# A change to a kernel

A Trainium2 kernel in raw Bass. Each change is traced through the code before it is run; then its result is given, and at the end why.

## The inputs

From the reference program:

~~~python
kernel_name = 'mk_gnn_resnorm_d1_gnn_r8_258065'
_drawn_inputs = setup_inputs
def setup_inputs(seed: int=0):
    np.random.seed(seed)
    _w = jnp.asarray
    def _rec_inputs():
        import jax
        import jax.numpy as jnp
        _gk = jax.random.key(seed)
        x = -0.0003713 + 1 * jax.random.normal(jax.random.fold_in(_gk, 1), (6250, 256), jnp.float32)
        src = jax.random.randint(jax.random.fold_in(_gk, 2), (100000,), 0, 6250, jnp.int32)
        dst = jax.random.randint(jax.random.fold_in(_gk, 3), (100000,), 0, 6250, jnp.int32)
        _o = jnp.argsort(dst, stable=True)
        src = src[_o]
        dst = dst[_o]
        edge_type_5 = jax.random.randint(jax.random.fold_in(_gk, 12), (100000,), 0, 5, jnp.int32)
        return (x, src, dst, edge_type_5)
    x, src, dst, edge_type_5 = _rec_inputs()
    def _L0_gnn_setup():
        import jax, jax.numpy as jnp
        import numpy as np
        N = 6250
        E = 100000
        IN = 256
        HEADS = 4
        OUT = 64
        R = 5
        HD = HEADS * OUT
        key = jax.random.key(seed)
        ks = jax.random.split(key, 10)
        x = jax.random.normal(ks[0], (N, IN), jnp.float32)
        src = jax.random.randint(ks[1], (E,), 0, N, jnp.int32)
        dst = jax.random.randint(ks[2], (E,), 0, N, jnp.int32)
        edge_index = jnp.stack([src, dst])
        edge_type = jax.random.randint(ks[3], (E,), 0, R, jnp.int32)
        wlim = float(np.sqrt(6.0 / (IN + HD)))
        blim = float(1.0 / np.sqrt(IN))
        Wq = jax.random.uniform(ks[4], (R, IN, HD), jnp.float32, -wlim, wlim)
        Wk = jax.random.uniform(ks[5], (R, IN, HD), jnp.float32, -wlim, wlim)
        Wv = jax.random.uniform(ks[6], (R, IN, HD), jnp.float32, -wlim, wlim)
        bq = jax.random.uniform(ks[7], (R, HD), jnp.float32, -blim, blim)
        bk = jax.random.uniform(ks[8], (R, HD), jnp.float32, -blim, blim)
        bv = jax.random.uniform(ks[9], (R, HD), jnp.float32, -blim, blim)
        bias = jnp.zeros((HD,), jnp.float32)
        return {'x': x, 'edge_index': edge_index, 'edge_type': edge_type, 'Wq': Wq, 'bq': bq, 'Wk': Wk, 'bk': bk, 'Wv': Wv, 'bv': bv, 'bias': bias}
    _L0_gnn_all = _L0_gnn_setup()
    _L0_gnn_in = {k: v for k, v in _L0_gnn_all.items() if k in ('Wq', 'bq', 'Wk', 'bk', 'Wv', 'bv', 'bias')}
    del _L0_gnn_all
    return {'x': x, 'src': src, 'dst': dst, 'edge_type_5': edge_type_5, 'L0_gnn_Wq': _L0_gnn_in['Wq'], 'L0_gnn_bq': _L0_gnn_in['bq'], 'L0_gnn_Wk': _L0_gnn_in['Wk'], 'L0_gnn_bk': _L0_gnn_in['bk'], 'L0_gnn_Wv': _L0_gnn_in['Wv'], 'L0_gnn_bv': _L0_gnn_in['bv'], 'L0_gnn_bias': _L0_gnn_in['bias']}
def setup_inputs(seed=0):
    import zlib
    import numpy as np
    out = dict(_drawn_inputs(seed))
    spreads = {'L0_gnn_bias': (0.0, 0.1)}
    factors = {'L0_gnn_bq': 3.653, 'L0_gnn_bk': 8.0}
    for name, (base, spread) in spreads.items():
        noise = np.random.default_rng([zlib.crc32(name.encode()), seed]).standard_normal(out[name].shape)
        drawn = base * np.exp(spread * noise) if base else spread * noise
        out[name] = jnp.asarray(drawn.astype(out[name].dtype))
    for name, factor in factors.items():
        out[name] = (out[name] * factor).astype(out[name].dtype)
    return out
~~~

## The kernel

This version passes the check below. Parts that the changes do not touch are left out, as marked.

~~~python
from contextlib import ExitStack
import concourse.bass as bass
from concourse import mybir
P = 128
# ... lines 5 to 11 stand in the diff
    D = C // H
    E = src.shape[0]
    KC = C // P
    NT = -(-N // P)
# ... lines 16 to 19 left out
    UNITS = 3 * R
    QC = -(-R // 2)
    NOQ = NT * QC
    NO = NOQ + NT * R
    CH = 2 * C
    SRCS = 8192
    F = 1024
    FH = F // P
# ... lines 28 to 32 left out
    HI = 8192
    DUMMY = R * SRCS
    G = 32
    NCK = -(-(E + P * NT) // (P * G))
    TT = NCK * G
    USED = -(-(E + P * NT) // P)
    SB = 4
# ... lines 40 to 60 stand in the diff
    def add_layer(kind, dist):
        nonlocal cur
        NET.append((kind, dist, 0, cur))
        NET.append((kind, dist, 1, cur))
        cur = 1 - cur
# ... lines 66 to 69 left out
    for k in range(11, 18):
# ... lines 71 to 73 left out
        cur = 1 - cur
# ... lines 75 to 77 left out
        cur = 1 - cur
# ... lines 79 to 83 left out
    turn_at = {}
    pe_at, sort_at, ahead, seen = 9.0, 0.0, 0, 0
    OS = None
    for o in range(NO):
        pe_at += (3.7, 3.5, 1.9)[o % QC] if o < NOQ else 2.6
        if ahead < len(TURNS):
            entry, kind, _ = TURNS[ahead]
            if pe_at >= sort_at + entry - seen - 1.5:
                turn_at[o] = ahead
                turned = max(pe_at, sort_at + entry - seen) + 2
                pe_at = turned
# ... lines 95 to 103 stand in the diff
    with ctx:
        def sb(name, shape, dt=f32):
            return ctx.enter_context(nc.sbuf_tensor(name, shape, dt))
        def sem(name):
            return ctx.enter_context(nc.semaphore(name))
# ... lines 109 to 116 stand in the diff
        nrel = sb("nrel", [P, TT])
        XF = sb("XF", [P, NCK, P + 1], bf16)
        PEN = sb("PEN", [P, P + 1], bf16)
        anyc = sb("anyc", [P, NCK, 4])
# ... lines 121 to 126 left out
        region = sb("region", [P, REGION])
        top = 0
        def cut(words):
            nonlocal top
            top += words
            assert top <= REGION, top
            return region[:, top - words:top]
        w_sb = cut(KC * UNITS * C).rearrange("p (k u c) -> p k u c", k=KC, c=C)
        b_sb = cut(2 * R * C)
        b3 = cut(R * C // 2)[0:3].bitcast(bf16)
        XS = 4
        x_sb = cut(XS * C).rearrange("p (s c) -> p s c", s=XS)
        stage_q = cut(2 * R * C).rearrange("p (s w) -> p s w", s=2)
        PQ = 14
        pq = cut(PQ * C).rearrange("p (s c) -> p s c", s=PQ)
        stage = cut(2 * 2 * R * C).rearrange("p (s w) -> p s w", s=2)
        bq_sb = stage[:, 1, 0:R * C]
        keys = [cut(F), cut(F)]
        lof, real, segi_w, is_head, is_tail = cut(TT), cut(TT), cut(TT), cut(TT), cut(TT)
        segi = segi_w.bitcast(i32)
# ... lines 147 to 149 left out
        part_i = cut(2).bitcast(i32)
# ... lines 151 to 154 left out
        iota_i = cut(W).bitcast(i32)
        by_head = cut(2 * P).rearrange("p (s n) -> p s n", s=2)
        bias_in, bias_r = cut(C)[0:R], cut(C)[0:R]
# ... lines 158 to 174 stand in the diff
        S_sb = cut(P)
        ends = cut(2 * P).rearrange("p (d n) -> p d n", d=2)
        M_sb, x_ex, D_sb = cut(P), cut(P), cut(P)
        full, d_sb, al = ends, x_ex, S_sb
        alT = cut(H * G).rearrange("p (h g) -> p h g", h=H)
        edge_rows = cut(4 * (P + 1))[0:1]
        rows = edge_rows.rearrange("p (d n) -> p d n", d=4)[:, :, 1:P + 1]
# ... lines 182 to 192 stand in the diff
        segc = cut(1)
        eq, pn = cut(64), cut(64)
        mk = cut(H * 64).rearrange("p (h n) -> p h n", h=H)
# ... lines 196 to 201 left out
        bank = [sums[:, i, :] for i in range(4)]
        pairs = ctx.enter_context(nc.psum_tensor("pairs", [P, 2, 512], f32))
        bank += [pairs[:, i, :] for i in range(2)]
        bank += [ctx.enter_context(nc.psum_tensor(f"bank{i}", [P, 512], f32)) for i in (6, 7)]
        qk = pairs.rearrange("p b (i w) -> p (b i) w", w=C)
# ... lines 207 to 210 left out
        s_w = [sem(f"s_w{r}") for r in range(R)]
        s_wq = sem("s_wq")
        s_b, s_bq = sem("s_b"), sem("s_bq")
        s_bin, s_split, s_b3 = sem("s_bias_in"), sem("s_bias_split"), sem("s_bias_rows")
        s_bias = sem("s_bias")
# ... lines 216 to 222 stand in the diff
        s_qout = [sem("s_qout0"), sem("s_qout1")]
        s_dve = sem("s_dve")
        s_sort, s_turn, s_back = sem("s_sort"), sem("s_turn"), sem("s_back")
# ... lines 226 to 234 stand in the diff
                                                    sem("s_aT"), sem("s_alT"))
        s_oh = sem("s_oh")
        s_pay, s_agg, s_acc, s_rec, s_recc = sem("s_pay"), sem("s_agg"), sem("s_acc"), sem("s_rec"), sem("s_recc")
# ... lines 238 to 244 left out
        class Chain:
            def __init__(self, eng, sem):
                self.eng, self.sem, self.n = eng, sem, 0
            def go(self, ins):
                self.n += 1
                ins.then_inc(self.sem, 1)
# ... lines 251 to 255 left out
        def chunk(o):
# ... lines 257 to 259 left out
            return (o - NOQ) // R, (o - NOQ) % R * CH, CH
        def wait_evicted(eng, o):
            if o < OA:
                eng.wait_ge(s_evA, o + 1)
# ... lines 264 to 280 stand in the diff
            assert NT % 4 == 1
            k = min(4, NT - 4 * g)
# ... lines 283 to 287 left out
        def _(pool):
            c = Chain(pool, s_pool)
            def diagonal(t, base, step):
                c(nc.gpsimd.memset(t[:], 0.0))
                c(nc.gpsimd.affine_select(out=t[:], in_=t[:], compare_op=ALU.not_equal, fill=1.0,
                                          base=base, pattern=[[step, P]], channel_multiplier=1))
            diagonal(ident, 0, -1)
            c(nc.gpsimd.iota(part_i[:, 0:1], [[1, 1]], base=0, channel_multiplier=1))
            c(nc.gpsimd.iota(dum_i[:], [[1, DUM]], base=0, channel_multiplier=DUM))
            for a in range(7):
# ... lines 298 to 303 stand in the diff
            diagonal(shiftm, 1, -1)
            diagonal(wrapm, 1 - P, -P)
# ... lines 306 to 309 left out
            c(nc.gpsimd.tensor_tensor(bias_r[:], bias_in[:], bias_hi[:], ALU.subtract))
# ... lines 311 to 349 stand in the diff
                pool.wait_ge(s_xf[t % XQ], 16 * (t // XQ + 1) + (16 if t == NT - 1 else 0))
                nc.gpsimd.tensor_tensor(xf[0:n, t % XQ, :], xf[0:n, t % XQ, :], bias_sb[0:n, :], ALU.add
                                        ).then_inc(s_xb, 1)
        @block.sync
        def _(sp):
            def load_x(t):
                n = nodes(t)
                sp.dma_start(x_sb[0:n, t % XS, :], x[t * P:t * P + n, :]).then_inc(s_x[t % XS], 16)
            load_x(0)
            sp.wait_ge(s_blank, 3)
            for a, v in ((src_i, src), (typ_i, etype), (dst_i, dst)):
                rows_in = v.rearrange("(p t) -> p t", t=T)
                for lo, hi in ((0, 112), (112, FULL)):
                    sp.dma_start(a[lo:hi, :], rows_in[lo:hi, :]).then_inc(s_edges, 16)
            for t in range(1, XS):
                load_x(t)
# ... lines 366 to 372 stand in the diff
            for q in range(R):
# ... lines 374 to 381 stand in the diff
                    load_x(t + XS)
                wait_evicted(sp, QC * (t + 1) - 1)
                for lo, hi in parts(t):
# ... lines 385 to 402 stand in the diff
                    sp.dma_start(xf[lo:hi, t % XQ, :], x[t * P + lo:t * P + hi, :]).then_inc(s_xf[t % XQ], 16)
            for t in range(XQ):
                load_xf(t)
            for u in range(NT + 4):
                if u + XQ < NT:
                    sp.wait_ge(s_y, u + 1)
                    load_xf(u + XQ)
                t = u - 4
                if t >= 0:
                    sp.wait_ge(s_o, t + 1)
# ... lines 413 to 417 left out
        def _(pe):
            pe.wait_ge(s_const, 1)
            def turn_x(t):
# ... lines 421 to 424 left out
                for k in range(KC):
                    done = nc.tensor.transpose(bank[4][:, k * P:k * P + n], x_sb[0:n, t % XS, k * P:(k + 1) * P],
                                               ident[0:n, 0:n])
                done.then_inc(s_xT, 1)
            def turn_keys(m):
                entry, kind, b = TURNS[m]
                pe.wait_ge(s_sort, entry)
                if m >= 2 and kind == "toT":
                    pe.wait_ge(s_back, m // 2)
                for half in (1, 0) if kind == "toR" else (0, 1):
                    for f in range(4):
                        fh = 4 * half + f
# ... lines 437 to 442 stand in the diff
                nc.tensor.matmul(bank[6][:, 0:TT - 512], sel0[:], nodef[:, 512:TT], start=True, stop=True)
                for u, (who, whose, first) in enumerate(((sel0, segp[:, 1:], 0), (selL, segp[:, 1:], G - 1),
                                                         (sel0, nodef, 0), (selL, nodef, G - 1))):
                    done = nc.tensor.matmul(bank[7][:, u * NCK:(u + 1) * NCK], who[:], whose[:, first:TT:G],
                                            start=True, stop=True)
                done.then_inc(s_cast, 1)
            def shift_rows():
                pe.wait_ge(s_castc, 1)
                for b, lo, hi in ((5, 0, 512), (6, 512, TT)):
                    nc.tensor.matmul(bank[b][:, 0:hi - lo], shiftm[:], segp[:, lo + 1:hi + 1], start=True, stop=False)
                    done = nc.tensor.matmul(bank[b][:, 0:hi - lo], wrapm[:], segp[:, lo:hi], start=False, stop=True)
# ... lines 454 to 464 left out
            for o in range(NO):
# ... lines 466 to 478 left out
                for k in range(KC):
                    done = nc.tensor.matmul(bank[o % 4][0:n, 0:w], acc[:, k, t * P:t * P + n],
                                            w_sb[:, k, :, :].rearrange("p u c -> p (u c)")[:, c0:c0 + w],
                                            start=(k == 0 and o >= OA), stop=(k == KC - 1))
                done.then_inc(s_proj, 1)
                if o < NOQ and o % QC == 0 and t + 1 < NT:
# ... lines 485 to 490 stand in the diff
                    shift_rows()
                if Z + 13 <= o < Z + 13 + NCK:
                    turn_same(o - Z - 13)
            def turn_rows(c, m):
                pe.wait_ge(s_ends, 2 * c + m + 1)
                for u, col in enumerate((ends[:, 0, P - 1:P], ends[:, 1, 0:1],
                                         anyc[:, c, 2 - 2 * m:3 - 2 * m], anyc[:, c, 3 - 2 * m:4 - 2 * m])):
                    done = nc.tensor.transpose(bank[7][0:1, u * P:(u + 1) * P], col, ident[:])
                done.then_inc(s_rowT, 1)
# ... lines 500 to 509 left out
            def weights_b(s):
# ... lines 511 to 519 left out
                if k == 3:
                    pe.wait_ge(s_al, c + 1)
                    nc.tensor.transpose(bank[6][:, P:2 * P], al[:], ident[:]).then_inc(s_aT, 1)
            def aggregate(q, tiles):
                if tiles[0] == 0:
                    pe.wait_ge(s_pay, q + 1)
                    pe.wait_ge(s_oh, q + 1)
                    if q > 0:
                        pe.wait_ge(s_acc, SB * q)
# ... lines 529 to 540 stand in the diff
                weights_b(s)
                if 0 <= q < NSB:
                    aggregate(q, (2, 3))
            pe.wait_ge(s_acc, TT)
            pe.wait_ge(s_recc, NCK)
            for u, t in enumerate((recM, recD, recS)):
                done = nc.tensor.transpose(bank[6][0:64, u * P:(u + 1) * P], t[:].rearrange("p s c -> p (s c)"), ident[:])
            done.then_inc(s_r1, 1)
            pe.wait_ge(s_r2, 1)
            for h in range(H):
                done = nc.tensor.transpose(bank[7][0:64, h * 64:(h + 1) * 64],
# ... lines 552 to 566 left out
            for t in range(NT):
# ... lines 568 to 571 left out
                for half in range(2):
                    done = nc.tensor.matmul(y[0:n, half * P:(half + 1) * P], acc[:, half, t * P:t * P + n], ident[:],
                                            start=True, stop=True)
                done.then_inc(s_yp, 1)
        @block.scalar
        def _(act):
            act.dma_start(bias_in[:], bq[:, :]).then_inc(s_bin, 16)
# ... lines 579 to 586 stand in the diff
                nc.scalar.copy(acc[:, :, t * P:t * P + n],
                               bank[4][:, 0:C].rearrange("p (k n) -> p k n", k=KC)[:, :, 0:n]).then_inc(s_xTc, 1)
            def evict(o):
                t, c0, w = chunk(o)
                n = nodes(t)
                if o < NOQ and o % QC == 0 and t >= 2:
                    act.wait_ge(s_qout[t % 2], 16 * (t // 2))
                if o >= NOQ and (o - NOQ) % R == 0 and t >= 2:
                    act.wait_ge(s_kvout[t % 2], 16 * (t // 2))
# ... lines 596 to 598 left out
            def store_kv(t):
                last = NOQ + R * (t + 1) - 1
# ... lines 601 to 654 left out
            def weights_b(s):
                c, k = piece(s)
                if k == 0:
                    act.wait_ge(s_ST, c + 1)
                    nc.scalar.copy(S_sb[:], bank[6][:, 0:P]).then_inc(s_S, 1)
# ... lines 660 to 663 left out
                if k == 3:
                    act.wait_ge(s_D, c + 1)
# ... lines 666 to 695 stand in the diff
                if 0 <= q < NSB:
# ... lines 697 to 708 left out
            for g in range((NT + 3) // 4):
                n, lo, k = group(g)
# ... lines 711 to 716 left out
        def _(dve):
# ... lines 718 to 721 left out
            first = keys[0].bitcast(u16).rearrange("p (f z) -> p f z", z=2)
# ... lines 723 to 729 left out
            c.go(nc.vector.tensor_scalar(first[:, T:T + DUM, 1], dum_i[:], float(HI), None, ALU.add))
            c(nc.vector.tensor_scalar(part_i[:, 1:2], part_i[:, 0:1], 1, None, ALU.bitwise_and))
# ... lines 732 to 737 stand in the diff
            c(nc.vector.tensor_scalar(first[:, 0:T, 1], dst_i[:], float(HI), None, ALU.add))
            c(nc.vector.tensor_scalar(keys[1][:], keys[0][:], odd[:, 0:1], None, ALU.mult))
            def sort_entry(e):
                kind, v, half, b = NET[e]
                if half == 0 and kind in ("flip", "half"):
                    dve.wait_ge(s_sort, e)
# ... lines 744 to 756 left out
                else:
# ... lines 758 to 760 left out
                    if kind == "sign":
                        nc.vector.tensor_tensor(keys[1 - b].rearrange("p (f n) -> p f n", n=P)[:, 4 * half:4 * half + 4, :],
                                                ps, signs[:, v, :].unsqueeze(1).broadcast_to([P, 4, P]), ALU.mult
                                                ).then_inc(s_sort, 1)
                    else:
                        nc.vector.tensor_copy(cT.rearrange("e (p f) -> e f p", f=FH)[:, 4 * half:4 * half + 4, :], ps
                                              ).then_inc(s_sort, 1)
            def indices(step):
                two = cT.bitcast(u16).rearrange("p (f z) -> p f z", z=2)
                if step == 0:
                    dve.wait_ge(s_sort, len(NET))
# ... lines 772 to 782 stand in the diff
                    c.go(nc.vector.tensor_copy(segp[:, 1:TT + 1], segi[:]))
                    c(nc.vector.tensor_scalar(segi[:], segi[:], 7, None, ALU.bitwise_and))
# ... lines 785 to 791 left out
                if step == 4:
                    nc.vector.tensor_scalar(nodef[:], nodef[:], float(P * NT), None, ALU.min).then_inc(s_node, 1)
# ... lines 794 to 843 left out
                if step == 15 + NCK:
                    dve.wait_ge(s_X, NCK)
                    c.go(nc.vector.tensor_reduce(anyc[:, :, 0], XF[:, :, 0:P], AX.X, ALU.min))
# ... lines 847 to 854 stand in the diff
            dve.wait_ge(s_bq, 16 * R)
            for o in range(OS, NO):
                t, c0, w = chunk(o)
                n = nodes(t)
                if OA <= o < NOQ:
                    if o % QC == 0:
                        dve.wait_ge(s_qout[t % 2], 16 * (t // 2))
                    dve.wait_ge(s_proj, o + 1)
                    q0 = c0 - 2 * R * C
                    nc.vector.tensor_tensor(stage_q[0:n, t % 2, q0:q0 + w], bank[o % 4][0:n, 0:w],
                                            bq_sb[0:n, q0:q0 + w], ALU.add).then_inc(s_evD, 1)
                if o >= NOQ:
# ... lines 867 to 869 left out
                    nc.vector.tensor_tensor(stage[0:n, t % 2, c0:c0 + w], bank[o % 4][0:n, 0:w],
                                            b_sb[0:n, c0:c0 + w], ALU.add).then_inc(s_evD, 1)
                if o >= Z + 4:
                    indices(o - Z)
            dve.wait_ge(s_proj, NO)
            dve.wait_ge(s_evA, OA)
            dve.wait_ge(s_evD, NO - OA)
            dve.wait_ge(s_kvout[0], 16 * (NT // 2 + 2 * R))
            dve.wait_ge(s_kvout[1], 16 * (NT // 2))
            dve.wait_ge(s_qout[0], 16 * (NT // 2 + 2))
            dve.wait_ge(s_qout[1], 16 * (NT // 2))
# ... lines 881 to 893 stand in the diff
                                                    op[0], op[1])
# ... lines 895 to 933 left out
            def accumulate(q):
# ... lines 935 to 945 left out
                nc.vector.tensor_reduce(recP[:, q % PERC, :].rearrange("p (h r) -> p h r", h=2),
                                        sums[:, :, 0:2 * W].rearrange("p i (h n) -> p h n i", h=2)[:, :, P:W, :],
                                        AX.X, ALU.add).then_inc(s_rec, 1)
# ... lines 949 to 954 left out
            for s in range(NSB + LAG):
# ... lines 956 to 961 stand in the diff
                if q > 0:
# ... lines 963 to 966 left out
            dve.wait_ge(s_agg, TT)
# ... lines 968 to 1057 left out
~~~

## The check

Each version is built for the chip and then run in the instruction-level simulator with its race detector on. The run must end, and the outputs must be finite and agree with the reference within bounds. A version can fail by a data race, a semaphore race, a deadlock, NaN or inf, wrong values, a read of memory that it has not written, or a refusal by the build. The simulator fills memory that was never written with NaN and refuses most reads of bytes that still belong to an earlier tile. The race detector takes semaphore waits and drains, with what follows from them, as order. Queue order serves between TensorE's matmuls and transposes, except in the row-tile case below; on another engine it does not order a compute instruction's write after an earlier compute instruction's read, whatever the distance. It also counts as data races, when nothing orders them, two engines on one PSUM bank and 32-partition quadrant, reads included; two matmuls from different row tiles of one tiling mode into one bank and quadrant; and two Pool instructions in which different Q7 cores both read or both write the same 16 partitions, the cores being counted from each operand's start partition. A wait on an engine's compute instruction covers its earlier compute instructions. Most reads of SBUF or PSUM bytes last written under another tensor's name are refused, padding included.

## Change 1, to the kernel above

~~~diff
--- before.py
+++ after.py
@@ -5,7 +5,7 @@
 def gnn_kernel(nc, x, src, dst, etype, Wq, bq, Wk, bk, Wv, bv, bias, out):
     f32, i32, u16, bf16 = mybir.dt.float32, mybir.dt.int32, mybir.dt.uint16, mybir.dt.bfloat16
     ALU, ACT, AX = mybir.AluOpType, mybir.ActivationFunctionType, mybir.AxisListType
-    DVE = mybir.EngineType.DVE
+    DVE, SPE = mybir.EngineType.DVE, mybir.EngineType.SP
     N, C = x.shape
     R = Wq.shape[0]
     H = 4
@@ -40,21 +40,30 @@
     NSB = TT // SB
     PERC = G // SB
     LAG = 12
-    KS = 14
+    KL = 5
+    KS = 19
+    KSTEP = next(k for k in range(1, KS) if k * KL % KS == 1)
     QS = 3
     W = P + 2
     ACCW = P * NT
     N0MAX = P * (NT - 1)
-    AHEAD = [SB if s < 12 else (2, 2, 1, 2, 2)[s % 5] for s in range(NSB)]
-    PRE = [s * SB + i for s in range(NSB) for i in range(AHEAD[s])]
-    NPRE = len(PRE)
-    assert TT - SB < USED and max(PRE) < TT - SB + AHEAD[NSB - 1] <= USED
+    assert TT - SB < USED <= TT
+    RB = 32
+    ROWS = -(-USED // FH)
+    BLK = -(-(N * R + ROWS + ROWS * (RB - 1)) // (RB * P))
+    NQ = BLK * RB
     EASE = 72
+    assert F % RB == 0 and FH * P == F
     kv_tab = nc.dram_tensor("kv_tab", (R * N, 2 * C), f32).ap()
-    q_tab = nc.dram_tensor("q_tab", (N * R, C), f32).ap()
-    q_pre = nc.dram_tensor("q_pre", (NPRE * P, C), f32).ap()
+    q_tab = nc.dram_tensor("q_tab", (N * 8, C), f32).ap()
+    q_seg = nc.dram_tensor("q_seg", (NQ * P, C), f32).ap()
+    seg_tab = nc.dram_tensor("seg_tab", (P * F // RB, RB), i32).ap()
+    rel_tab = nc.dram_tensor("rel_tab", (P, F), bf16).ap()
+    base_tab = nc.dram_tensor("base_tab", (P, FH), i32).ap()
     kv_rows = kv_tab.rearrange("(r n) c -> n r c", n=N)
-    q_rows = q_tab.rearrange("(n r) c -> n r c", r=R)
+    q_rows = q_tab.rearrange("(n r) c -> n r c", r=8)[:, 0:R, :]
+    q_seg_rows = q_seg.rearrange("(b q i) c -> b i q c", q=P, i=RB)
+    rel_rows = rel_tab.rearrange("p f -> (p f)")
     NET = []
     TURNS = []
     cur = 1
@@ -95,9 +104,11 @@
                 sort_at = turned
                 seen = entry
                 ahead += 1
-        elif OS is None and pe_at >= sort_at + 22:
+        elif OS is None and pe_at >= sort_at + 100:
             OS = o
     OA = QC * (OS // QC + 1)
+    OP = OS - 3
+    assert OP not in turn_at and OP > max(turn_at)
     Z = NOQ - 3
     assert OS < OA < NOQ and Z + 15 + NCK + 4 < NO, Z
     ctx = ExitStack()
@@ -109,8 +120,9 @@
         ident = sb("ident", [P, P])
         iota_f = sb("iota_f", [P, W])
         eps_t = sb("eps_t", [P, 1])
+        part_f = sb("part_f", [P, 1])
         kvidx = sb("kvidx", [P, TT], i32)
-        qidx = sb("qidx", [P, TT], i32)
+        base_row = sb("base_row", [1, TT], i32)
         n0i = sb("n0i", [1, TT], i32)
         reci = sb("reci", [1, 2 * NCK], i32)
         same = sb("same", [P, NCK - 1])
@@ -158,17 +170,28 @@
         bias_hi, bias_mid, bias_lo = (cut(C // 2)[0:R].bitcast(bf16) for _ in range(3))
         ones3 = cut(P // 2)[0:3].bitcast(bf16)
         by_head_next = cut(2 * P)[0:1].rearrange("p (s n) -> p s n", s=2)
+        seg_list, blk_i = cut(NQ).bitcast(i32), cut(BLK).bitcast(i32)
         cT = keys[1 - cur]
         other = keys[cur]
         nodef = other[:, 0:TT]
         XT = bits_i.rearrange("p k n -> p (k n)").bitcast(f32)[:, 0:TT + 1]
         n0f = signs.rearrange("p k n -> p (k n)")[0:1, 0:TT]
-        ones = ident
+        pqf, st0, st1 = pq.rearrange("p s c -> p (s c)"), stage[:, 0, :], stage[:, 1, R * C:2 * R * C]
+        rk, word, place = keys[cur], pqf[:, 0:F].bitcast(i32), pqf[:, F:2 * F].bitcast(i32)
+        rel_b, base_i = pqf[:, 2 * F:2 * F + F // 2].bitcast(bf16), pqf[:, 5 * F // 2:5 * F // 2 + FH].bitcast(i32)
+        seg_r, first_r, cum = st0[:, 0:F].bitcast(i32), st0[:, F:2 * F], st1[:, 0:F]
+        moved = first_r.bitcast(i32)
+        tri, base_l = st0[:, 2 * F:2 * F + P], st0[:, 2 * F + P:2 * F + P + FH]
+        nblk, b32 = st0[:, 2 * F + 2 * P:2 * F + 2 * P + 1], st0[:, 2 * F + 2 * P + 1:2 * F + 2 * P + 2]
+        cmp32 = st0[:, 2 * F + 2 * P + 8:2 * F + 2 * P + 8 + RB]
+        below = st0[:, 0:BLK * P].rearrange("p (b n) -> p b n", b=BLK)
+        bval, bcnt, bmax = (pqf[:, 3 * F + 16 * u:3 * F + 16 * u + BLK] for u in range(3))
         top = 0
-        ring = cut(KS * SB * 2 * C).rearrange("p (s i w) -> p s i w", s=KS, i=SB)
-        FIRST = KC * UNITS * C // (SB * 2 * C)
-        assert all(AHEAD[s] == SB for s in range(FIRST))
-        qring = cut(QS * SB * C).rearrange("p (s i w) -> p s i w", s=QS, i=SB)
+        RING = SB * KS * C
+        ring_v = cut(RING + C)
+        ring_k = ring_v[:, C:C + RING].rearrange("p (i l c) -> p i l c", i=SB, l=KS)
+        ring_row = ring_v
+        ring_v = ring_v[:, 0:RING].rearrange("p (i l c) -> p i l c", i=SB, l=KS)
         oneh = cut(2 * SB * W).rearrange("p (s i n) -> p s i n", s=2, i=SB)
         recP = cut(PERC * 4).rearrange("p (s w) -> p s w", s=PERC)
         sc = cut(2 * H * G).rearrange("p (s h g) -> p s h g", s=2, h=H)
@@ -182,11 +205,16 @@
         cfw, cbw = edge_rows[:, 0:P + 1], edge_rows[:, P + 2:2 * P + 3]
         car = cut(2)
         XQ = 8
-        early = (NSB - KS) % KS
-        assert early + 1 < KS
-        top = early * SB * 2 * C
+        late = top
+        qring = cut(QS * SB * C).rearrange("p (s i w) -> p s i w", s=QS, i=SB)
+        bcr = cut(QS * SB * P // 2).bitcast(bf16).rearrange("p (s w) -> p s w", s=QS)
+        oht = cut(2 * SB * P).rearrange("p (s w) -> p s w", s=2)
+        prod = cut(SB * C).rearrange("p (i w) -> p i w", i=SB)
+        top = late
         xf = cut(XQ * C).rearrange("p (s c) -> p s c", s=XQ)
         bias_sb = cut(C)
+        assert top <= late + QS * SB * C
+        top = late + QS * SB * C + QS * SB * P // 2 + 2 * SB * P + SB * C
         of = cut(8 * C).rearrange("p (s c) -> p s c", s=8)
         ys = cut(8 * C).rearrange("p (s c) -> p s c", s=8)
         M4, D4, w4, dw4, rd4, wn4, mg4, d4 = cut(H), cut(H), cut(H), cut(H), cut(H), cut(H), cut(H), cut(H)
@@ -216,7 +244,8 @@
         s_x = [sem(f"s_x{i}") for i in range(XS)]
         s_xT, s_xTc = sem("s_xT"), sem("s_xTc")
         s_proj, s_evA, s_evD = sem("s_proj"), sem("s_evicted_act"), sem("s_evicted_dve")
-        s_qready = sem("s_qready")
+        s_ranks, s_nblk, s_prefix, s_blocks = sem("s_ranks"), sem("s_nblk"), sem("s_prefix"), sem("s_blocks")
+        s_tabs, s_list, s_base = sem("s_tabs"), sem("s_list"), sem("s_base_row")
         s_pq = [sem(f"s_pq{i}") for i in range(PQ)]
         s_pqout = [sem(f"s_pqout{i}") for i in range(PQ)]
         s_kvout = [sem("s_kvout0"), sem("s_kvout1")]
@@ -226,9 +255,10 @@
         s_node, s_cast, s_castc, s_shift, s_XT, s_rep, s_XR, s_X = (sem("s_node"), sem("s_cast"), sem("s_castc"),
                                                               sem("s_shift"), sem("s_XT"), sem("s_rep"), sem("s_XR"), sem("s_X"))
         s_ready = sem("s_ready")
-        s_got = [sem(f"s_got{i}") for i in range(KS)]
+        s_got = [sem(f"s_got{i}") for i in range(KL)]
         s_gotq = [sem(f"s_gotq{i}") for i in range(QS)]
-        s_lift, s_sc = sem("s_lifted"), sem("s_sc")
+        s_rel = [sem(f"s_rel{i}") for i in range(QS)]
+        s_oht, s_lift, s_mul, s_sc = sem("s_oht"), sem("s_lifted"), sem("s_mul"), sem("s_sc")
         s_ST, s_S, s_ends, s_rowT, s_row, s_cr, s_carT, s_car = (
             sem("s_ST"), sem("s_S"), sem("s_ends"), sem("s_rowT"), sem("s_row"), sem("s_cr"), sem("s_carT"), sem("s_car"))
         s_M, s_d, s_exp, s_D, s_al, s_aT, s_alT = (sem("s_M"), sem("s_d"), sem("s_exp"), sem("s_D"), sem("s_al"),
@@ -264,17 +294,18 @@
             else:
                 eng.wait_ge(s_evD, o - OA + 1)
         def gathered(s):
-            last = 2 * (TT - USED) if s == NSB - 1 else 0
-            return 16 * (sum(2 * SB - n for n in AHEAD[s % KS:s + 1:KS]) - last)
+            return 16 * SB * (s // KL + 1) - (16 * (TT - USED) if s == NSB - 1 else 0)
+        def spot(s):
+            return KSTEP * s % KS
         def piece(s):
             c, k = (s + 1) // PERC - 1, (s + 1) % PERC
             return (c, k) if 0 <= c < NCK else (0, PERC)
         def done_chunks(j):
-            done = (j - EASE) * (NO - NOQ) // NPRE
+            done = (j - EASE) * (NO - NOQ) // NQ
             return NOQ - OA + done if done > 0 else 0
         def wait_pq_out(eng):
             for i in range(PQ):
-                eng.wait_ge(s_pqout[i], 16 * len(range(i, NPRE, PQ)))
+                eng.wait_ge(s_pqout[i], 16 * len(range(i, NQ, PQ)))
         def nodes(t):
             return P if t < NT - 1 else LASTN
         def group(g):
@@ -298,6 +329,7 @@
                 c(nc.gpsimd.iota(bits_i[:, a, :], [[0, P >> (a + 1)], [-2, 2], [0, 1 << a]], base=1,
                                  channel_multiplier=0))
             c(nc.gpsimd.iota(bits_i[:, 7, :], [[0, P]], base=1, channel_multiplier=0))
+            c(nc.gpsimd.iota(place[:], [[1, F]], base=1, channel_multiplier=0))
             nc.gpsimd.iota(iota_i[:], [[1, W]], base=0, channel_multiplier=0).then_inc(s_const, 1)
             diagonal(sel0, 0, 0)
             diagonal(selL, 1 - P, 0)
@@ -311,39 +343,42 @@
             c(nc.gpsimd.tensor_copy(bias_mid[:], bias_r[:]))
             c(nc.gpsimd.tensor_tensor(bias_r[:], bias_r[:], bias_mid[:], ALU.subtract))
             nc.gpsimd.tensor_copy(bias_lo[:], bias_r[:]).then_inc(s_split, 1)
-            pool.wait_ge(s_qready, 1)
-            for j in range(NPRE):
+            pool.wait_ge(s_ranks, 1)
+            pool.dma_start(rel_tab[:, :], rel_b[:]).then_inc(s_tabs, 16)
+            pool.wait_ge(s_blocks, 1)
+            pool.dma_start(base_tab[:, :], base_i[:]).then_inc(s_tabs, 16)
+            pool.dma_start(seg_tab.rearrange("(p b) i -> p (b i)", p=P), place[:]).then_inc(s_tabs, 16)
+            pool.wait_ge(s_tabs, 48)
+            pool.dma_start(base_row[:], base_tab.rearrange("p f -> (p f)")[0:TT].rearrange("(o t) -> o t", o=1)
+                           ).then_inc(s_base, 16)
+            for b in range(BLK):
+                pool.indirect_dma_start(seg_list[:, b * RB:(b + 1) * RB], None, seg_tab,
+                                        bass.IndirectOffsetOnAxis(ap=blk_i[:, b:b + 1], axis=0)).then_inc(s_list, 16)
+            pool.wait_ge(s_list, 16 * BLK)
+            pool.wait_ge(s_qout[0], 16 * (NT // 2 + 2))
+            pool.wait_ge(s_qout[1], 16 * (NT // 2))
+            for j in range(NQ):
                 if done_chunks(j) > 0:
                     pool.wait_ge(s_evD, done_chunks(j))
-                stored = min(PRE[j] + 1, NT)
-                if PRE[j] < NT:
-                    pool.wait_ge(s_qout[(stored - 1) % 2], 16 * ((stored + 1) // 2) + (16 if stored == NT else 0))
                 if j >= PQ:
                     pool.wait_ge(s_pqout[j % PQ], 16 * (j // PQ))
-                pool.indirect_dma_start(pq[:, j % PQ, :], None, q_tab[0:min(stored * P, N) * R, :],
-                                        bass.IndirectOffsetOnAxis(ap=qidx[:, PRE[j]:PRE[j] + 1], axis=0)
+                pool.indirect_dma_start(pq[:, j % PQ, :], None, q_tab,
+                                        bass.IndirectOffsetOnAxis(ap=seg_list[:, j:j + 1], axis=0)
                                         ).then_inc(s_pq[j % PQ], 16)
-            pool.wait_ge(s_kvout[0], 16 * (NT // 2 + 2 * R))
-            pool.wait_ge(s_kvout[1], 16 * (NT // 2))
+            pool.wait_ge(s_ready, 1)
             for s in range(NSB):
-                if s == FIRST:
-                    pool.wait_ge(s_ready, 1)
-                if s >= KS:
-                    pool.wait_ge(s_agg, SB * (s - KS + 1))
-                if s >= QS:
-                    pool.wait_ge(s_lift, s - QS + 1)
+                if s >= KS - KL:
+                    pool.wait_ge(s_agg, SB * (s - KS + KL + 1))
+                if s >= KL:
+                    pool.wait_ge(s_mul, s - KL + 1)
                 for i in range(SB):
                     t = s * SB + i
                     if t >= USED:
                         continue
-                    pool.indirect_dma_start(ring[:, s % KS, i, :], None, kv_tab,
+                    a = (i * KS + spot(s)) * C
+                    pool.indirect_dma_start(ring_row[:, a:a + 2 * C], None, kv_tab,
                                             bass.IndirectOffsetOnAxis(ap=kvidx[:, t:t + 1], axis=0)
-                                            ).then_inc(s_got[s % KS], 16)
-                    if i < AHEAD[s]:
-                        continue
-                    pool.indirect_dma_start(qring[:, s % QS, i, :], None, q_tab,
-                                            bass.IndirectOffsetOnAxis(ap=qidx[:, t:t + 1], axis=0)
-                                            ).then_inc(s_got[s % KS], 16)
+                                            ).then_inc(s_got[s % KL], 16)
             pool.wait_ge(s_bias, 16)
             for t in range(NT):
                 n = nodes(t)
@@ -366,7 +401,7 @@
             sp.wait_ge(s_split, 1)
             for j, part in enumerate((bias_hi, bias_mid, bias_lo)):
                 sp.dma_start(b3[j:j + 1, :].rearrange("o (u c) -> o u c", c=C), part[:]).then_inc(s_b3, 16)
-            for u, b in ((0, bk), (1, bv)):
+            for u, b in ((0, bv), (1, bk)):
                 for q in range(R):
                     sp.dma_start(b_sb[:, (2 * q + u) * C:(2 * q + u + 1) * C],
                                  b[q:q + 1, :].broadcast_to([P, C])).then_inc(s_b, 16)
@@ -374,8 +409,7 @@
                 sp.dma_start(bq_sb[:, q * C:(q + 1) * C], bq[q:q + 1, :].broadcast_to([P, C])).then_inc(s_bq, 16)
             def keep_queries(j):
                 sp.wait_ge(s_pq[j % PQ], 16 * (j // PQ + 1))
-                sp.dma_start(q_pre[j * P:(j + 1) * P, :], pq[:, j % PQ, :]).then_inc(s_pqout[j % PQ], 16)
-            first = (OS + 2) // QC
+                sp.dma_start(q_seg_rows[j // RB, j % RB], pq[:, j % PQ, :]).then_inc(s_pqout[j % PQ], 16)
             for t in range(NT):
                 if t + XS < NT:
                     sp.wait_ge(s_xT, t + 1)
@@ -385,18 +419,22 @@
                     sp.dma_start(q_rows[t * P + lo:t * P + hi, :, :],
                                  stage_q[lo:hi, t % 2, :].rearrange("p (r c) -> p r c", r=R)
                                  ).then_inc(s_qout[t % 2], 16)
-                if t >= first:
-                    for j in range(4 * (t - first), 4 * (t - first) + 4):
-                        keep_queries(j)
-            for j in range(4 * (NT - first), NPRE):
+            for j in range(NQ):
                 keep_queries(j)
             sp.wait_ge(s_ready, 1)
-            for j, t in enumerate(PRE):
-                s, i = t // SB, t % SB
+            sp.wait_ge(s_base, 16)
+            for s in range(NSB):
                 if s >= QS:
                     sp.wait_ge(s_lift, s - QS + 1)
-                sp.dma_start(qring[:, s % QS, i, :], q_pre[j * P:(j + 1) * P, :]).then_inc(s_gotq[s % QS], 16)
-            sp.wait_ge(s_agg, SB * (NSB - KS + 2))
+                sp.dma_start(bcr[:, s % QS, :],
+                             rel_rows[s * SB * P:(s + 1) * SB * P].rearrange("(o w) -> o w", o=1).broadcast_to([P, SB * P])
+                             ).then_inc(s_rel[s % QS], 16)
+                _, at = nc.values_load_multi_w_load_instructions(
+                    base_row[0:1, s * SB:(s + 1) * SB], engines=[SPE], min_val=0, max_val=(NQ - 1) * P,
+                    skip_runtime_bounds_check_because="the program limits them")
+                for i in range(SB):
+                    sp.dma_start(qring[:, s % QS, i, :], q_seg[bass.ds(at[i], P), :]).then_inc(s_gotq[s % QS], 16)
+            sp.wait_ge(s_lift, NSB)
             sp.dma_start(bias_sb[:], bias.rearrange("(o c) -> o c", o=1).broadcast_to([P, C])).then_inc(s_bias, 16)
             def load_xf(t):
                 for lo, hi in parts(t):
@@ -437,6 +475,11 @@
                         done = nc.tensor.transpose(bank[5 + half][:, f * P:(f + 1) * P],
                                                    keys[b][:, fh * P:(fh + 1) * P], ident[:])
                     done.then_inc(s_turn, 1)
+            def prefix():
+                pe.wait_ge(s_nblk, 1)
+                nc.tensor.matmul(bank[7][:, 0:1], tri[:], nblk[:], start=True, stop=True)
+                nc.tensor.matmul(bank[7][:, P:2 * P], nblk[:].broadcast_to([P, P]), tri[:], start=True, stop=True
+                                 ).then_inc(s_prefix, 1)
             def cast_rows():
                 pe.wait_ge(s_node, 1)
                 nc.tensor.matmul(bank[5][:, 0:512], sel0[:], nodef[:, 0:512], start=True, stop=True)
@@ -485,6 +528,8 @@
                     turn_x(t + 1)
                 if o in turn_at:
                     turn_keys(turn_at[o])
+                if o == OP:
+                    prefix()
                 if o == Z + 5:
                     cast_rows()
                 if o == Z + 8:
@@ -529,12 +574,23 @@
                         pe.wait_ge(s_rec, q)
                 for i in tiles:
                     for h in range(2):
-                        done = nc.tensor.matmul(bank[i][:, h * W:(h + 1) * W], ring[:, q % KS, i, h * P:(h + 1) * P],
+                        done = nc.tensor.matmul(bank[i][:, h * W:(h + 1) * W], ring_v[:, i, spot(q), h * P:(h + 1) * P],
                                                 oneh[:, q % 2, i, :], start=True, stop=True)
                     done.then_inc(s_agg, 1)
+            def lift(s):
+                pe.wait_ge(s_gotq[s % QS], 16 * SB * (s // QS + 1))
+                pe.wait_ge(s_oht, s + 1)
+                if s > 0:
+                    pe.wait_ge(s_mul, s)
+                for i in range(SB):
+                    done = nc.tensor.matmul(qk[:, i, :], oht[:, s % 2, i * P:(i + 1) * P], qring[:, s % QS, i, :],
+                                            start=True, stop=True)
+                done.then_inc(s_lift, 1)
             pe.wait_ge(s_ready, 1)
             for s in range(NSB + LAG):
                 q = s - LAG + 1
+                if s < NSB:
+                    lift(s)
                 weights_a(s)
                 if 0 <= q < NSB:
                     aggregate(q, (0, 1))
@@ -579,8 +635,8 @@
             for r in range(R):
                 act.dma_start(w_sb[:, :, 2 * R + r, :], Wq[r].rearrange("(k p) c -> p k c", k=KC)).then_inc(s_wq, 16)
             for r in range(R):
-                act.dma_start(w_sb[:, :, 2 * r, :], Wk[r].rearrange("(k p) c -> p k c", k=KC)).then_inc(s_w[r], 16)
-                act.dma_start(w_sb[:, :, 2 * r + 1, :], Wv[r].rearrange("(k p) c -> p k c", k=KC)).then_inc(s_w[r], 16)
+                act.dma_start(w_sb[:, :, 2 * r + 1, :], Wk[r].rearrange("(k p) c -> p k c", k=KC)).then_inc(s_w[r], 16)
+                act.dma_start(w_sb[:, :, 2 * r, :], Wv[r].rearrange("(k p) c -> p k c", k=KC)).then_inc(s_w[r], 16)
             def copy_xT(t):
                 n = nodes(t)
                 act.wait_ge(s_xT, t + 1)
@@ -666,30 +722,21 @@
                     nc.scalar.copy(recD[:, :, c], D_sb[:, 0:P:P - 1])
                     act.wait_ge(s_aT, c + 1)
                     nc.scalar.copy(alT[:], bank[6][:, P:2 * P].rearrange("p (h g) -> p h g", h=H)).then_inc(s_alT, 1)
-            def lift(s):
-                act.wait_ge(s_got[s % KS], gathered(s))
-                act.wait_ge(s_gotq[s % QS], 16 * sum(AHEAD[s % QS:s + 1:QS]))
-                if s > 0:
-                    act.wait_ge(s_sc, s)
-                nc.scalar.copy(qk, qring[:, s % QS, :, :]).then_inc(s_lift, 1)
             def payload(q, tiles):
                 if tiles[0] == 0:
                     act.wait_ge(s_alT, q // PERC + 1)
-                    act.wait_ge(s_got[q % KS], gathered(q))
-                    act.wait_ge(s_sc, q + 1)
+                    act.wait_ge(s_got[q % KL], gathered(q))
                 for i in tiles:
                     g = SB * (q % PERC) + i
                     for h in range(H):
-                        done = nc.scalar.activation(ring[:, q % KS, i, h * D:(h + 1) * D],
-                                                    ring[:, q % KS, i, C + h * D:C + (h + 1) * D], ACT.Copy,
+                        done = nc.scalar.activation(ring_v[:, i, spot(q), h * D:(h + 1) * D],
+                                                    ring_v[:, i, spot(q), h * D:(h + 1) * D], ACT.Copy,
                                                     scale=alT[:, h, g:g + 1])
                 if tiles[-1] == SB - 1:
                     done.then_inc(s_pay, 1)
             act.wait_ge(s_ready, 1)
             for s in range(NSB + LAG):
                 q = s - LAG + 1
-                if s < NSB:
-                    lift(s)
                 if 0 <= q < NSB:
                     payload(q, (0, 1))
                 weights_a(s)
@@ -732,6 +779,7 @@
             c.go(nc.vector.tensor_scalar(odd[:], part_i[:, 1:2], -2.0, 1.0, ALU.mult, ALU.add))
             c.go(nc.vector.tensor_tensor(signs[:], bits_i[:, 0:7, :], bits_i[:, 1:8, :], ALU.mult))
             c.go(nc.vector.tensor_copy(iota_f[:], iota_i[:]))
+            c.go(nc.vector.tensor_copy(part_f[:], part_i[:, 0:1]))
             dve.wait_ge(s_edges, 96)
             c.go(nc.vector.scalar_tensor_tensor(out=first[:, 0:T, 0], in0=typ_i[:], scalar=float(SRCS), in1=src_i[:],
                                                 op0=ALU.mult, op1=ALU.add))
@@ -772,11 +820,6 @@
                     c.go(nc.vector.tensor_scalar(real[:], two[:, 0:TT, 0], float(DUMMY), None, ALU.is_lt))
                     c(nc.vector.tensor_scalar(segi[:], cT.bitcast(i32)[:, 0:TT], 13, 0xFFFF,
                                               ALU.logical_shift_right, ALU.bitwise_and))
-                    c(nc.vector.scalar_tensor_tensor(out=nrel[:], in0=two[:, 0:TT, 1], scalar=float(R - 8), in1=segi[:],
-                                                     op0=ALU.mult, op1=ALU.add))
-                    nc.vector.scalar_tensor_tensor(out=qidx[:], in0=nrel[:], scalar=float((8 - R) * HI), in1=real[:],
-                                                   op0=ALU.add, op1=ALU.mult).then_inc(s_qready, 1)
-                    dve.wait_ge(s_qready, 1)
                 if step == 1:
                     c.go(nc.vector.memset(segp[:, 0:1], -1.0))
                     c.go(nc.vector.tensor_copy(lof[:], two[:, 0:TT, 0]))
@@ -847,8 +890,53 @@
                 if step == 16 + NCK:
                     c(nc.vector.tensor_reduce(anyc[:, :, 1], XF[:, :, 1:P + 1], AX.X, ALU.min))
                     c(nc.vector.tensor_scalar(anyc[:, :, 2:4], anyc[:, :, 0:2], 1.0, BIG, ALU.subtract, ALU.mult))
+            def ranks():
+                lo = rk.bitcast(u16).rearrange("p (f z) -> p f z", z=2)[:, :, 0]
+                c.go(nc.vector.tensor_scalar(seg_r[:], rk.bitcast(i32), 13, 0xFFFF,
+                                             ALU.logical_shift_right, ALU.bitwise_and))
+                c.go(nc.vector.tensor_scalar(cum[:], lo, float(DUMMY), None, ALU.is_lt))
+                c.go(nc.vector.tensor_scalar(tri[:], iota_f[:, 0:P], part_f[:, 0:1], None, ALU.is_gt))
+                c.go(nc.vector.memset(first_r[:, 0:1], 1.0))
+                c(nc.vector.tensor_tensor(first_r[:, 1:F], seg_r[:, 1:F], seg_r[:, 0:F - 1], ALU.not_equal))
+                c(nc.vector.tensor_tensor(first_r[:], first_r[:], cum[:], ALU.mult))
+                c(nc.vector.tensor_tensor_scan(cum[:], first_r[:], first_r[:], 0.0, ALU.add, ALU.max))
+                c.go(nc.vector.tensor_tensor(place[:], place[:], cum[:], ALU.subtract))
+                c.go(nc.vector.tensor_scalar(base_l[:], cum[:, 0:F:P], 1.0, 0.0, ALU.subtract, ALU.max))
+                c(nc.vector.tensor_scalar(cmp32[:], iota_f[:, 0:RB], float(RB), cum[:, F - 1:F], ALU.mult, ALU.is_lt))
+                nc.vector.tensor_reduce(nblk[:], cmp32[:], AX.X, ALU.add).then_inc(s_nblk, 1)
+                nc.vector.scalar_tensor_tensor(out=rel_b.rearrange("p (f n) -> p f n", n=P),
+                                               in0=cum.rearrange("p (f n) -> p f n", n=P), scalar=1.0,
+                                               in1=base_l.unsqueeze(2).broadcast_to([P, FH, P]), op0=ALU.subtract,
+                                               op1=ALU.subtract).then_inc(s_ranks, 1)
+                c(nc.vector.scalar_tensor_tensor(out=word[:], in0=seg_r[:], scalar=10, in1=place[:],
+                                                 op0=ALU.logical_shift_left, op1=ALU.bitwise_or))
+                c(nc.vector.tensor_scalar(seg_r[:], first_r[:], -1.0, None, ALU.mult))
+                c(nc.vector.tensor_tensor(word[:], word[:], seg_r[:], ALU.bitwise_and))
+                for k in range(10):
+                    far = 1 << k
+                    c(nc.vector.tensor_scalar(seg_r[:], word[:], 31 - k, 31, ALU.logical_shift_left, ALU.arith_shift_right))
+                    c(nc.vector.tensor_tensor(moved[:], word[:], seg_r[:], ALU.bitwise_and))
+                    c(nc.vector.tensor_tensor(word[:], word[:], moved[:], ALU.bitwise_xor))
+                    c(nc.vector.tensor_tensor(word[:, 0:F - far], word[:, 0:F - far], moved[:, far:F], ALU.bitwise_or))
+                c(nc.vector.tensor_scalar(place[:], word[:], 10, None, ALU.logical_shift_right))
+                dve.wait_ge(s_prefix, 1)
+                before, row = bank[7][:, 0:1], bank[7][:, P:2 * P].unsqueeze(1).broadcast_to([P, BLK, P])
+                c.go(nc.vector.tensor_scalar(b32[:], before, float(RB), None, ALU.mult))
+                c(nc.vector.tensor_scalar(bval[:], iota_f[:, 0:BLK], float(P), part_f[:, 0:1], ALU.mult, ALU.add))
+                c.go(nc.vector.tensor_scalar(base_i[:], base_l[:], b32[:, 0:1], None, ALU.add))
+                c(nc.vector.tensor_tensor(below[:], row, bval.unsqueeze(2).broadcast_to([P, BLK, P]), ALU.is_le))
+                c(nc.vector.tensor_reduce(bcnt[:], below[:], AX.X, ALU.add))
+                c(nc.vector.tensor_tensor(below[:], below[:], row, ALU.mult))
+                c(nc.vector.tensor_reduce(bmax[:], below[:], AX.X, ALU.max))
+                c(nc.vector.tensor_tensor(bval[:], bval[:], bmax[:], ALU.subtract))
+                c(nc.vector.scalar_tensor_tensor(out=bval[:], in0=bcnt[:], scalar=float(F // RB), in1=bval[:],
+                                                 op0=ALU.mult, op1=ALU.add))
+                nc.vector.tensor_scalar(blk_i[:], bval[:], float(F // RB), float(P * F // RB - 1), ALU.subtract, ALU.min
+                                        ).then_inc(s_blocks, 1)
             for e in range(len(NET)):
                 sort_entry(e)
+            dve.wait_ge(s_sort, len(NET))
+            ranks()
             for step in range(4):
                 indices(step)
             dve.wait_ge(s_b, 16 * 2 * R)
@@ -881,13 +969,22 @@
             wait_pq_out(dve)
             c(nc.vector.memset(edge_rows[:], 0.0))
             nc.vector.memset(car[:], 0.0).then_inc(s_ready, 1)
+            def turned_one_hot(s):
+                dve.wait_ge(s_rel[s % QS], 16 * (s // QS + 1))
+                if s >= 2:
+                    dve.wait_ge(s_lift, s - 1)
+                nc.vector.tensor_scalar(oht[:, s % 2, :], bcr[:, s % QS, :], part_f[:, 0:1], None, ALU.is_equal
+                                        ).then_inc(s_oht, 1)
             def scores(s):
-                dve.wait_ge(s_got[s % KS], gathered(s))
+                dve.wait_ge(s_got[s % KL], gathered(s))
                 dve.wait_ge(s_lift, s + 1)
-                c(nc.vector.tensor_tensor(qk, ring[:, s % KS, :, 0:C], qk, ALU.mult))
+                if s > 0:
+                    dve.wait_ge(s_sc, s)
+                nc.vector.tensor_tensor(prod, ring_k[:, :, spot(s), :], qk, ALU.mult).then_inc(s_mul, 1)
+                dve.wait_ge(s_mul, s + 1)
                 g = SB * (s % PERC)
                 nc.vector.tensor_reduce(sc[:, (s // PERC) % 2, :, g:g + SB].rearrange("p h g -> p g h"),
-                                        qk.rearrange("p i (h d) -> p i h d", h=H), AX.X, ALU.add).then_inc(s_sc, 1)
+                                        prod.rearrange("p i (h d) -> p i h d", h=H), AX.X, ALU.add).then_inc(s_sc, 1)
             def scans(to, data, flags, op, start):
                 c.go(nc.vector.tensor_tensor_scan(to[:, 0, :], flags[:, 0:P], data[:], start[0], op[0], op[1]))
                 return nc.vector.tensor_tensor_scan(to[:, 1, ::-1], flags[:, P:0:-1], data[:, ::-1], start[1],
@@ -956,6 +1053,10 @@
                 q = s - LAG + 1
                 if s < ACCW // PART:
                     c(nc.vector.memset(acc[:, :, s * PART:(s + 1) * PART], 0.0))
+                if s == 0:
+                    turned_one_hot(0)
+                if s + 1 < NSB:
+                    turned_one_hot(s + 1)
                 if 0 <= q < NSB:
                     one_hot(q)
                 weights_a(s)
~~~

### Trace

1. Hunks in order.
- Constants: SPE; KL=5, KS=19, KSTEP; RB, ROWS, BLK, NQ; DRAM q_tab (N*8), q_seg, seg_tab, rel_tab, base_tab.
- OS threshold raised to 100; OP=OS-3.
- part_f and base_row added, qidx removed.
- Region: seg_list, blk_i, views into pq and stage; ring_v/ring_k interleaved; qring, bcr, oht, prod; xf and bias_sb over qring.
- Semaphores: s_ranks, s_nblk, s_prefix, s_blocks, s_tabs, s_list, s_base, s_rel, s_oht, s_mul; s_got has 5.
- Pool: iota of `place`, tables, NQ gathers, kv gathers with new waits.
- SP: V bias first; q_seg stores; per-s rel broadcast and four register-addressed q loads; wait on s_lift before bias_sb.
- PE: prefix() in bank 7, lift() into qk. ACT: swapped weights, lift removed, payload in place. DVE: ranks(), turned_one_hot, scores through prod.

2. Numbers: NT=49, NCK=26, TT=832, USED=831, NSB=208. ROWS=104, BLK=ceil(34578/4096)=9, NQ=288, so q_seg has 36864 rows. KSTEP: 4*5%19=1, so spot(s)=4s%19.

3. Does the word give a legal q_tab row? The key is (dst+8192)<<16 | typ*8192+src; `13, 0xFFFF` leaves dst*8+typ, at most 49996 < 50000. q_rows writes types 0 to 4 of each node, and `first_r*cum` keeps only low halves below DUMMY, types 0 to 4. Other list words are 0, row 0, which is written.

4. Compaction. place = position+1-cum, so a first element holds its distance, at most 1023 (10 bits). seg<<10 stays under 2^26. Moving by the low bits first: neighbours differ by 1+(d'-d), and after k bits by 1 plus a multiple of 2^k, so none collide. `moved` aliases first_r, last read in the `-1.0` multiply. Integer shifts and masks work on raw bits in the Vector engine, as the Trainium skill's page on DVE scalar operands and raw-bit mode says.

5. Order in ranks(). Instructions are emitted before c sees them, so any wait follows. Does c.go wait? The lines that would show it are left out. If it does not, `first_r[:,1:F]` reads seg_r behind three instructions with no wait. The printed kept pair `c.go(tensor_copy(segp..., segi))`, then `c(tensor_scalar(segi, segi...))`, is a write after read with nothing else between, and as the check is worded above it would likely be refused if c.go gave no order. And `c(part_i[:,1:2])` followed by odd shows that c orders too. So both forms order; a remaining doubt, as the body is unseen.

6. Unchained ones: nblk is read only by PE after s_nblk; rel_b only by Pool's DMA after s_ranks; blk_i only by Pool's indirect DMAs after s_blocks. tri is earlier than nblk, so s_nblk covers it.

7. Prefix. tri[k,m]=m>k, so column 0 is the exclusive prefix, and the second matmul gives it along the row. For block v=128b+p: bcnt-1 is the last row with before<=v, bmax its start; blk=32*(bcnt-1)+v-bmax. Empty rows share a start and the last one wins, which owns v. Past the total: row 127, clamp 4095, zeros. seg_list[q, 32b+i] then goes to q_seg row 4096b+32q+i = 32v+i, as `"(b q i) c -> b i q c"` says. All 36864 rows are written, so no NaN meets a zero in lift. Base is at most 34578, below (NQ-1)*P=36736.

8. Bank 7: does anything meet prefix there? Turns use banks 5 and 6; cast_rows waits s_node, which DVE increments after its bank 7 reads. Each DVE op reading the row has one PSUM tensor. PE waits at OP, after the last turn (`OP > max(turn_at)`), and DVE needs nothing later for nblk: no cycle.

9. Overlays. word/place/rel_b/base_i/bval lie in pq (up to 3113 of 3584 words). Gather 0 writes pq after s_blocks, s_tabs 48 and s_list, so the readers are finished. below covers st0[0:1152], over seg_r and moved, both finished; tri starts at 2048. cmp32 ends at 2344 < 2560. stage is first evicted into at o>=NOQ, after s_prefix and the chained ops.

10. seg_list and blk_i add 297 words to phase one; phase two's ring part falls from 31744 to 25600. REGION is in unseen lines, so no total can be formed. The asserts on OS depend on unseen turn counts.

11. Ring. Gather s writes V at spot(s), K at the next slot, which is V's slot for s+5. V(s) falls on K(s-5): `s_mul, s-KL+1` covers it. K(s) falls on V(s-14): `s_agg, SB*(s-KS+KL+1)` = 4(s-13) covers it. First trip with that wait: s=14, 4 increments, subbatch 0. Spot 18 of i spills into slot 0 of i+1, the same subbatch s+5; for i=3 into the extra C words. The swapped `(0, bv), (1, bk)` and Wk at 2r+1 agree.

12. Counts: gathered(s)=64*(s//5+1), less 16 at s=207. Gather s follows mul s-5, so one subbatch is in flight per semaphore. For tile 831 nothing is gathered; both slots hold older finite data, and the other three gathers' waits order DVE and ACT behind the earlier users.

13. Payload lost `act.wait_ge(s_sc, q + 1)`. It now writes in place over V, which scores never reads; K(q-5), formerly there, was read before the gather. Closed by s_got.

14. q pipeline. SP s waits s_lift>=s-2, so lift s-3 is done; that needed oht s-3, so bcr and qring slots are free. oht(s) waits s_lift>=s-1. lift(s) waits s_mul>=s, freeing qk. prod waits s_sc>=s. Four q loads per s, the last included, match `16*SB*(s//QS+1)`. Cycle? At trip s DVE's oht(s+1) needs lift(s-1), which PE issues first in trip s-1; its mul(s-2) is older. Gather s needs agg s-14, while q=s-11. None.

15. rel is 0..127, or -1 before any real edge; exact in bf16. oht[r,e] is K=rank, M=edge, giving q per edge. Two 256-column products share a bank, each start and stop, so cleared bits harm nothing, as the Trainium skill's PSUM page explains for packed non-accumulating writes.

16. DRAM order: gathers wait both s_qout totals; SP q_seg reads follow s_ready, after wait_pq_out; rel_tab and base_row follow s_base. kv reads follow s_ready, after s_kvout. `done_chunks` at j=287 stays below NO-OA.

17. Tail: xf plus bias_sb is 2304 of qring's 3072 words; `sp.wait_ge(s_lift, NSB)` closes every qring read, and Pool follows s_bias.

18. Registers for 832 loaded values on SP: the allocator is unseen; no printed line shows a refusal.

19. Weighing: no fault follows. The riskiest access is gather s writing K over V(s-14), closed by `s_agg, SB * (s - KS + KL + 1)`. Doubt remains over the chain class, REGION and the asserts. The forecast is a pass.

Verdict before the run: it passes the check (chance of passing: 77 in 100).

### Result

The version failed with a data race.

~~~text
RaceCondition: Single-core race (core 0)
READ(region) without proper synchronization with prior op WRITE(region) which is DVE instruction #341, but this READ is only synchronized with DVE instructions through #340.
Prior Instruction I-24011 : DVE TensorScalarPtr wait:S[s_sort]>=322 out=[dt.int32@region_set+18048:[[34650, 128], [1, 1024]]] in=[dt.int32@region_set+23168:[[34650, 128], [1, 1024]], 13, 65535] op0=AluOpType.logical_shift_right reverse0=False op1=AluOpType.bitwise_and reverse1=False apply_transpose=False is_tensor_scalar_addr=False is_scalar_tensor_tensor=False is_tensor_tensor_scan=False negate_second_output=False  update:S[s_dve]++1
Current Instruction I-24015 : DVE TensorTensor out=[dt.float32@region_set+19073:[[34650, 128], [1, 1023]]] in=[dt.int32@region_set+18049:[[34650, 128], [1, 1023]], dt.int32@region_set+18048:[[34650, 128], [1, 1023]]] op=AluOpType.not_equal  update:S[s_dve]++1
~~~

## Trying a fix

The message names a DVE read after a DVE write. Prior #341 is the first line of `ranks()`, the shift by 13 into `seg_r` (region+18048). The current instruction is the `not_equal` into `first_r[:, 1:F]`, which reads `seg_r` and is ordered only through #340. Between them stand `cum`, `tri` and the memset, all sent by `c.go`, which therefore increments `s_dve` but makes no wait; `c` likely waits after its instruction. Step 5 raised this case and dismissed it. The change set it off with its new `c.go` run. A repair must supply a wait or an explicit drain before the comparison. Placing it at the memset covers all four writes. The other `c.go` results in `ranks()` have a `c` between them and their readers.

~~~diff
--- before.py
+++ after.py
@@ -897,5 +897,5 @@
                 c.go(nc.vector.tensor_scalar(cum[:], lo, float(DUMMY), None, ALU.is_lt))
                 c.go(nc.vector.tensor_scalar(tri[:], iota_f[:, 0:P], part_f[:, 0:1], None, ALU.is_gt))
-                c.go(nc.vector.memset(first_r[:, 0:1], 1.0))
+                c(nc.vector.memset(first_r[:, 0:1], 1.0))
                 c(nc.vector.tensor_tensor(first_r[:, 1:F], seg_r[:, 1:F], seg_r[:, 0:F - 1], ALU.not_equal))
                 c(nc.vector.tensor_tensor(first_r[:], first_r[:], cum[:], ALU.mult))
~~~

The memset's `c` waits for its own count on `s_dve`, which covers the `seg_r` shift, `cum` and `tri`. Later, the `c` on `cmp32` covers `place` and `base_l`, and the `c` on `bval` covers `b32`. No count or space changes. What may still be hidden lies after this point: the integer forms in the compaction, register loads on SP and the new ring's waits, none of which this run reached. That leaves a moderate risk. Chance of passing: 77 in 100.

The patched version passed the check.

The pass confirms that this one missing wait was the fault. The patched version was not run on a chip. The patch cures it: the comparison now waits for its `seg_r` input. It keeps the whole change. That `c(...)` waits after its instruction rests on lines of the class that are left out; the message and the pass bear it out. The try calls the shift "the first line of `ranks()`"; it is the first instruction, after the `lo` view. No other place shows the slip.

## Why change 1 failed

The rule comes from the checker: a Vector read of bytes that an earlier Vector instruction wrote needs a wait or a drain that covers the write, since queue order does not serve there. Before the change there was no `ranks()`; the similar shift into `segi` in `indices` was issued under `c(...)`.

On a chip, only the checker objects, as far as evidence goes. The Trainium skill's VectorE page says its DRAIN does not make same-engine read-after-write safe, but its measured stale reads disappeared with one intervening Vector op. Here three stand between. This kernel itself was not run on a chip, and the same page reports that AWS's compiler still wants a semaphore.

The trace in hindsight. Step 5 went wrong. It found the exact pair, then closed it with "So both forms order". That assumed `c.go` waits.

Its evidence was a write after read in `segi`, which proves no wait, since that pair is accepted though `c.go` makes none; the printed lines do not show why that pair is accepted. The `part_i` to `odd` pair speaks for `c(...)` only.

The printed body of `go` adds to `self.n` and calls `then_inc`, with no wait visible. The new code also uses the forms selectively: `b32` under `c.go`, then `bval` under `c(...)`, then `base_i`, which reads `b32`. That placement fits a `c(...)` that waits and a `c.go` that does not, though alone it does not prove it. Steps 6 and 9 depend on chaining, but their own pairs hold under the right reading. Step 19 named the chain class as a doubt without following it, and its "no fault follows" was false.

To carry over. In new Vector code that mixes a counting-only form with a counting-and-waiting form, check for each read that a waiting call, or another wait or drain that covers the write, stands between it and the write; where a run of `c.go` calls ends just before a dependent `c(...)` with nothing of that kind between, that read is unordered, since the wait of `c(...)` comes after it.
